# A change to a kernel

A Trainium2 kernel in Tile for eight cores. Each change is traced through the code before it is run; then its result is given, and at the end why.

## The inputs

From the reference program:

~~~python
kernel_name = 'mk_hybrid_d1_jaxref_r8_6f90a3'
~~~

The reference program's inputs, by name, type and shape, before any split over the cores:

~~~text
L0_attn_a_x: bfloat16 [4, 1024, 128]
L0_attn_a_w_attn: bfloat16 [256, 128]
L0_attn_a_b_attn: bfloat16 [256]
L0_attn_a_w_k2: bfloat16 [128, 128]
L0_attn_a_b_k2: bfloat16 [128]
L0_attn_a_w_proj: bfloat16 [128, 128]
L0_attn_a_b_proj: bfloat16 [128]
L0_attn_b_W_in: bfloat16 [128, 512]
L0_attn_b_conv_w: bfloat16 [256, 1, 4]
L0_attn_b_conv_b: bfloat16 [256]
L0_attn_b_W_x: bfloat16 [256, 96]
L0_attn_b_W_dt: bfloat16 [64, 256]
L0_attn_b_b_dt: bfloat16 [256]
L0_attn_b_A_log: bfloat16 [256, 16]
L0_attn_b_D: bfloat16 [256]
L0_attn_b_W_out: bfloat16 [256, 128]
L0_ffn_sw1: bfloat16 [128, 256]
L0_ffn_sw2: bfloat16 [128, 256]
L0_ffn_sw3: bfloat16 [256, 128]
L0_ffn_ew1: bfloat16 [8, 128, 256]
L0_ffn_ew2: bfloat16 [8, 128, 256]
L0_ffn_ew3: bfloat16 [8, 256, 128]
L0_ffn_rw: bfloat16 [128, 8]
L0_ffn_rb: bfloat16 [8]
~~~

## The kernel

This version passes the check below. Parts that the changes do not touch are left out, as marked.

~~~python
import contextlib
import numpy as np
from concourse import mybir, bass
from concourse.libnrt import PhysicalAddress
from concourse.kernels.custom_comms.operand import DstId, remote_transfer
from concourse.kernels.custom_comms.subchip_allgather import plan
A = mybir.ActivationFunctionType
O = mybir.AluOpType
BF, HF, F32, U32 = mybir.dt.bfloat16, mybir.dt.float16, mybir.dt.float32, mybir.dt.uint32
T, D = 1024, 128
LS = [256, 512, 256]
NCH = len(LS)
ST = [sum(LS[:c]) for c in range(NCH)]
# ... lines 14 to 26 left out
def kernel(tc, ins, outs):
    nc = tc.nc
    V, S, G, PE = nc.vector, nc.scalar, nc.gpsimd, nc.tensor
    i_ = lambda n: ins["L0_" + n]
    k = K()
    with contextlib.ExitStack() as st:
# ... lines 33 to 35 left out
        def sb(name, shape, dt=HF, bufs=1):
            return P.tile(shape, dt, tag=name, name=name, bufs=bufs)
# ... lines 38 to 41 left out
        def pv():
            return pt_("pv", 1)
        def ab(dt=F32):
            return pt_("ab", 2, [128, 512] if dt == F32 else [128, 1024], dt)
        def acc():
            return pt_("acc", 1)
# ... lines 48 to 51 left out
        def silu_table():
            if k.table != "silu":
                S.preload_act_table_set("silu_and_others")
                k.table = "silu"
# ... lines 56 to 60 left out
        cc = st.enter_context(tc.collective(
            replica_groups=[list(range(8))],
            shared_outs=[t[:] for t in yfull + xm + yrec + every], sems=4 * NCH))
# ... lines 64 to 83 left out
        blk = (ii[:, None] // 32 == ii[None] // 32) & (ii[:, None] % 32 < 8) & (ii[None] % 32 < 8)
# ... lines 85 to 124 left out
        yar = sb("yar", [128, 8, 8, 32])
        eau = sb("eau", [128, 8, 8, 32])
# ... lines 127 to 177 left out
        blockm = tab[:, 128:256]
# ... lines 179 to 182 left out
        idh = th[:, 0:128]
# ... lines 184 to 194 left out
        def weights():
            V.tensor_copy(selb[:], sel)
            ps = sc()
            for m in range(3):
                PE.matmul(ps[:, m // 2, (m % 2) * 256:(m % 2) * 256 + 256], lhsT=wnat[:, m, :], rhs=selb[:], start=True, stop=True)
            S.copy(wpad[:, 0:2, :].rearrange("p a b -> p (a b)"), ps[:, 0, :])
            S.copy(wpad[:, 2, :], ps[:, 1, 0:256])
        bcol = sb("bcol", [128, 2, 3], F32)
        bt = sb("bt", [128, 2], F32)
        def biases():
            ps = ab()
            for g in range(2):
                PE.matmul(ps[:, 3 * g:3 * g + 3], lhsT=selb[:, g * 128:(g + 1) * 128], rhs=bnat[:], start=(g == 0), stop=(g == 1))
            V.tensor_copy(bcol[:], ps[:, 0:6].rearrange("p (g m) -> p g m", g=2))
            V.tensor_scalar(bcol[:, :, 1], bcol[:, :, 1], row8, None, op0=O.add)
            V.tensor_scalar(bt[:], bcol[:, :, 2], 0.01 * SC, None, op0=O.mult)
# ... lines 211 to 214 left out
        def bound1():
            V.tensor_tensor(sq[:], wnat[:, 0:2, :], wnat[:, 0:2, :], op=O.mult)
            V.tensor_reduce(nr_[:], sq[:], axis=mybir.AxisListType.X, op=O.add)
            G.tensor_tensor(nr_[:], nr_[:], half[:], op=O.pow)
        def bound2():
# ... lines 220 to 224 left out
            V.scalar_tensor_tensor(nr_[:], nr_[:], 11.32, ba_[:], op0=O.mult, op1=O.add)
            V.tensor_tensor(pr_[:], nr_[:, 0:1], nr_[:, 1:2], op=O.mult)
            ps = ab()
# ... lines 228 to 231 left out
        def flag():
            k.flag = nc.values_load(k.fl[0:1, 0:1], engines=(mybir.EngineType.PE, mybir.EngineType.DVE), min_val=0, max_val=1)
        def true_max(cs):
            with tc.If(k.flag > 0):
                nm = sb("nm", [128, 8, 32], HF)
                mrow = sb("mrow", [128, 8], F32)
                V.memset(nm[:], 0.0)
                for t in range(ST[cs[0]] // 128, (ST[cs[-1]] + LS[cs[-1]]) // 128):
                    ts = slice(t * 128, t * 128 + 128)
                    for h in range(8):
                        g, j = h // 4, h % 4
                        rows = slice(32 * j, 32 * j + 8)
                        ps = sc()
                        pf = ps[:].rearrange("p a b -> p (a b)")
                        for o in range(0, (t + 1) * 128, 512):
                            w = min(512, (t + 1) * 128 - o)
                            PE.matmul(pf[:, o:o + w], lhsT=qT[rows, g, ts], rhs=kT[rows, g, o:o + w], start=True, stop=True, tile_position=(32 * j, 0))
                        V.scalar_tensor_tensor(pf[:, ts], strict, -1e30, pf[:, ts], op0=O.mult, op1=O.add)
                        V.tensor_reduce(mrow[:, h:h + 1], pf[:, 0:(t + 1) * 128], axis=mybir.AxisListType.X, op=O.max)
                    V.tensor_scalar(nm[:, :, 8], mrow[:], -1.0, None, op0=O.mult)
                    pt = ab(HF)
                    for g in range(2):
                        PE.transpose(pt[:, g * 128:(g + 1) * 128], nm[:, 4 * g:4 * g + 4, :].rearrange("p j i -> p (j i)"), idh)
                    V.tensor_tensor(qT[:, :, ts], qT[:, :, ts], pt[:, 0:256].rearrange("p (g t) -> p g t", g=2), op=O.add)
        xn = sb("xn", [128, 8, D])
        xnT = sb("xnT", [128, T + 1])
        qT = sb("qT", [128, 2, T])
        kT = sb("kT", [128, 2, T])
        qaT = sb("qaT", [128, 2, T])
        kaT = sb("kaT", [128, 2, T])
        katok = sb("katok", [128, 8, 256])
        vsh = sb("vsh", [128, 8, 64])
        k.S = None
# ... lines 265 to 267 left out
        def xstats(lo, hi):
            a, b = lo // 128, hi // 128
            for t in range(a, b):
                V.bn_stats(xst[:, t, :], xt[:, t, :])
            for t in range(a, b):
                V.bn_aggr(xmv[:, t, :], xst[:, t, :])
            rstd(xmv[:, a:b], xve[:, a:b], b - a)
        def xapply(lo, hi):
            a, n = lo // 128, (hi - lo) // 128
            ps = ab(HF)
            for t in range(a, a + n):
                V.tensor_scalar(xn[:, t, :], xt[:, t, :], xmv[:, t, 0:1], xve[:, t:t + 1], op0=O.subtract, op1=O.mult)
            for t in range(n):
                PE.transpose(ps[:, t * 128:(t + 1) * 128], xn[:, a + t, :], idh)
            V.tensor_copy(xnT[:, lo:hi], ps[:, 0:hi - lo])
        def qk(lo, hi):
            w = hi - lo
            for g in range(2):
                gs = slice(g * 128, g * 128 + 128)
                p1 = ab()
                PE.matmul(p1[:, 0:w], lhsT=wpad[:, 0, gs], rhs=xnT[:, lo:hi], start=True, stop=True)
                V.tensor_scalar(qT[:, g, lo:hi], p1[:, 0:w], bcol[:, g, 0:1], None, op0=O.add)
                p1 = ab()
                PE.matmul(p1[:, 0:w], lhsT=wpad[:, 1, gs], rhs=xnT[:, lo:hi], start=True, stop=True)
                S.activation(kT[:, g, lo:hi], p1[:, 0:w], A.Identity, bias=bcol[:, g, 1:2])
        def vproj(lo, hi):
            ps = ab()
            a, n = lo // 128, (hi - lo) // 128
            for t in range(n):
                PE.matmul(ps[:, t * 64:(t + 1) * 64], lhsT=xnT[:, lo + t * 128:lo + t * 128 + 128], rhs=vsel[:], start=(t == 0), stop=(t == n - 1))
            V.tensor_copy(vaug[:, a:a + n, :, 0:8], ps[:, 0:n * 64].rearrange("p (t h i) -> p t h i", t=n, h=8))
        def qaka(lo, hi):
            w = hi - lo
            for g in range(2):
                gs = slice(g * 128, g * 128 + 128)
                V.scalar_tensor_tensor(qaT[:, g, lo:hi], qT[:, g, lo:hi], 0.02, qT[:, g, lo:hi], op0=O.mult, op1=O.min)
                p2 = ab()
                PE.matmul(p2[:, 0:w], lhsT=wpad[:, 2, gs], rhs=xnT[:, lo:hi], start=True, stop=True)
                S.activation(kaT[:, g, lo:hi], p2[:, 0:w], A.Tanh, bias=bt[:, g:g + 1], scale=0.01 * SC)
                V.tensor_scalar(kaT[:, g, lo:hi], kaT[:, g, lo:hi], 0.5 * SC, 0.5 * SC, op0=O.mult, op1=O.add)
        def vshift(ts):
            ps = ab()
            for t in ts:
                o = t * 128 + 1
                PE.matmul(ps[:, (t - ts[0]) * 64:(t - ts[0] + 1) * 64], lhsT=xnT[:, o:o + 128], rhs=vsel[:], start=(t == ts[0]), stop=(t == ts[-1]))
            n = len(ts)
            V.tensor_copy(vsh[:, ts[0]:ts[0] + n, :], ps[:, 0:n * 64].rearrange("p (t f) -> p t f", t=n))
        def katoks(lo, hi):
            a, n = lo // 128, (hi - lo) // 128
            for g in range(2):
                ps = ab(HF)
                for t in range(n):
                    PE.transpose(ps[:, t * 128:(t + 1) * 128], kaT[:, g, lo + t * 128:lo + t * 128 + 128], idh)
                V.tensor_copy(katok[:, a:a + n, g * 128:(g + 1) * 128], ps[:, 0:n * 128].rearrange("p (t f) -> p t f", t=n))
        class Attn:
            def __init__(self, c):
                self.c, self.kb0, self.L, self.s0 = c, ST[c] // 128, LS[c], ST[c]
                kb0 = self.kb0
                if LS[c] == 512:
# ... lines 327 to 329 left out
                self.work = [(g, pk) for g in range(2) for pk in packs]
                self.i = 0
                self.pend = []
                self.y = [None, None]
                self.done = [False, False]
            def score(self):
                c, L, s0 = self.c, self.L, self.s0
                g, pk = self.work[self.i]
                self.i += 1
                off, segs = 0, []
                for kb, dq in pk:
                    segs.append((kb, dq, off, L - 128 * dq))
                    off += L - 128 * dq
                pts = []
                for jp in range(2):
                    s_ = sc()
                    pt = sb("pt", [128, 2, 512], BF, 4)
# ... lines 347 to 353 stand in the diff
                    for kb, dq, o, w in segs:
                        if kb >= self.kb0:
                            G.affine_select(out=pt[:, :, o:o + 128], in_=pt[:, :, o:o + 128], pattern=[[0, 2], [1, 128]],
                                            compare_op=O.is_ge, fill=0.0, base=0, channel_multiplier=-1)
                    pts.append(pt)
                self.pend.append((g, pts, segs))
            def pvmm(self):
                g, pts, segs = self.pend.pop(0)
                first = self.y[g] is None
                if first:
                    self.y[g] = pv()
                last = self.kb0 + 2 if self.L == 512 else self.kb0 + 1
                for kb, dq, o, w in segs:
                    for j in range(4):
                        PE.matmul(self.y[g][32 * j:32 * j + 32, 128 * dq:self.L], lhsT=vaug[:, kb, 4 * g + j, :], rhs=pts[j // 2][:, j % 2, o:o + w],
                                  start=first, stop=(kb == last), tile_position=(0, 32 * j))
                    first = False
                if segs[-1][0] == last:
                    self.finish(g)
            def step(self, n=1):
                if k.table == "silu":
                    exp_table()
                for _ in range(n):
                    if self.i < len(self.work):
                        self.score()
                        if len(self.pend) > 1:
# ... lines 380 to 385 stand in the diff
                V.tensor_copy(ysb[:, 0:L], self.y[g][:, 0:L])
                ytp = ab()
                for t in range(n):
                    PE.transpose(ytp[:, t * 128:(t + 1) * 128], ysb[:, t * 128:(t + 1) * 128], idf)
                rec = sb("rec", [128, 4, 4], F32, 2)
                yt4 = ytp[:, 0:L].rearrange("p (t j i) -> p t j i", t=n, j=4)
                V.reciprocal(rec[:, 0:n], yt4[:, :, :, 8])
                tsl = slice(kb0, kb0 + n)
# ... lines 394 to 449 stand in the diff
        wpp = sb("wpp", [128, 4, 128], BF)
        bprh = sb("bprh", [1, D], BF)
        fl_ = lambda t: t[:].rearrange("p t d -> p (t d)")
        def proj(c):
            n = LS[c] // 256
            cc.wait_inc(cc.sems[c], 16, acquire=[yfull[c][:]], expected_ns=2500)
            ps = ab()
            for t in range(n):
                o = ps[:, t * 128:(t + 1) * 128]
                PE.matmul(o, lhsT=ones[:, 0:128], rhs=bprh[:], start=(t == 0), stop=False)
                for s in range(2):
# ... lines 461 to 497 stand in the diff
                for t in range(n):
                    o = lg[:, t * 8:t * 8 + 8]
                    PE.matmul(o, lhsT=self.xT[:, t * 128:(t + 1) * 128], rhs=rw[:], start=(t == 0), stop=False)
                    PE.matmul(o, lhsT=ones[:, 0:128], rhs=rb[:], start=False, stop=(t == n - 1))
                lgs, mx, mi, mf, gd, gw, g1, g2 = [sb(nm, [128, 2, w], dt, 2) for nm, w, dt in (
                    ("lgs", 8, F32), ("mx", 8, F32), ("mi", 8, U32), ("mf", 2, F32), ("gd", 1, F32), ("gw", 2, F32), ("g1", 8, F32), ("g2", 8, F32))]
                gt = self.gt = sb("gt", [128, 2, 8], HF, 2)
# ... lines 505 to 522 stand in the diff
                per = 512 // (2 * N)
                es = list(es)
                if self.big:
                    per *= 2
                for i in range(0, len(es), per):
                    blk = es[i:i + per]
                    w = 2 * N * len(blk)
                    s_ = sc() if self.big else ab()
                    sf = s_[:].rearrange("p a b -> p (a b)") if self.big else s_[:]
                    for q, e in enumerate(blk):
# ... lines 533 to 548 stand in the diff
                da = acc()
                pend = []
                per = 512 // N
                def down():
                    e, hh = pend.pop(0)
                    for h in range(2):
                        for t in range(n):
                            PE.matmul(da[:, t * 128:(t + 1) * 128], lhsT=hh[:, h * N + t * 128:h * N + (t + 1) * 128], rhs=w3[:, e, h, :],
                                      start=(e == 8 and h == 0 and t == 0), stop=(e == 7 and h == 1 and t == n - 1))
                def gate(e0):
                    s_ = ab()
                    for e in range(per):
                        for t in range(n):
                            o = e * N + t * 128
                            PE.matmul(s_[:, o:o + 128], lhsT=gt[:, t, e0 + e:e0 + e + 1].to_broadcast([128, 128]), rhs=idh,
                                      start=(o == 0), stop=(o == 384))
                    V.tensor_tensor(xg[:, e0:e0 + per, 0:N], s_[:].rearrange("p (b c) -> p b c", b=per), xT[:, 0:N].unsqueeze(1).to_broadcast([128, per, N]), op=O.mult)
                todo = list(range(0, 8, per))
                for e in EXP:
                    xr = xT[:, 0:N] if e == 8 else xg[:, e, 0:N]
                    s_ = ab()
                    for h in range(2):
                        PE.matmul(s_[:, h * N:(h + 1) * N], lhsT=w2[:, e, h * 128:(h + 1) * 128], rhs=xr, start=True, stop=True)
                    hh = sb("hh", [128, 512], HF, 3)
                    V.tensor_tensor(hh[:, 0:2 * N], self.sl[:, e, 0:2 * N], s_[:, 0:2 * N], op=O.mult)
                    pend.append((e, hh))
                    if e == 8:
                        gate(todo.pop(0))
                        if todo:
                            gate(todo.pop(0))
                    elif todo and e % 2 == 0:
# ... lines 580 to 587 stand in the diff
        tl2 = lambda c: [(x3[c][:, t, :], x4[c][:, t, :]) for t in range(LS[c] // 256)]
        wk = sb("wk", [128, 2, 4, D])
        cbf = sb("cbf", [128, 2], F32)
        na = sb("na", [128, 16], F32)
        dd = sb("dd", [128, 128])
        dcf = sb("dcf", [128, 1], F32)
        k.h = None
        def late_consts():
            V.tensor_copy(idb[:], idh)
            wpz = sb("wpz", [128, 4, 4, 32], BF)
            G.memset(wpz[:], 0.0)
            G.tensor_copy(wpz[:, :, :, 0:8], wpn[:].rearrange("p (s j i) -> p s j i", s=4, j=4))
            ps = ab(BF)
            for s in range(4):
                PE.transpose(ps[:, s * 128:(s + 1) * 128], wpz[:, s].rearrange("p j i -> p (j i)"), idb[:])
            V.tensor_copy(wpp[:].rearrange("p s d -> p (s d)"), ps[:, 0:512])
            bpr2 = sb("bpr2", [1, D], F32)
            G.tensor_scalar(bpr2[:], bpr[:], 2.0, None, op0=O.mult)
            G.tensor_copy(bprh[:], bpr2[:])
        def late_consts2():
            G.memset(xm[0][:, 0:4], 0.0)
            S.activation(na[:], alog[:], A.Exp)
            G.tensor_scalar(na[:], na[:], -1.0, None, op0=O.mult)
            for o in range(2):
                for q in range(4):
                    G.tensor_tensor(wk[:, o, q, :], winx[:, o, :], cwb[:, o, :, q], op=O.mult)
            G.tensor_copy(cbf[:], cb[:])
            G.tensor_copy(dcf[:], dcol[:])
# ... lines 616 to 622 stand in the diff
                self.c, self.L = c, LS[c]
            def head(self):
                c, L = self.c, self.L
                cc.wait_inc(cc.sems[NCH + c], 16, acquire=[xm[c][:]], expected_ns=2500)
                silu_table()
                xc = self.xc = sb("xc", [128, 2, 512], HF, 2)
                for o in range(2):
                    s_ = ab()
# ... lines 631 to 636 stand in the diff
                S.activation(self.zs[:, 0:L], zp[:, 0:L], A.Silu)
                if c + 1 < NCH:
                    V.tensor_copy(xm[c + 1][:, 0:4], xm[c][:, L:L + 4])
# ... lines 640 to 645 stand in the diff
                nc.sync.dma_start(out=scr[:, :], in_=xds[64:96, 0:L])
                self.bcs = []
                for q in range(4):
                    bc = sb("bc", [128, 2, 4, 512], HF, 2)
# ... lines 650 to 657 stand in the diff
                t1 = sb("t1", [128, 512], F32)
                self.delta = delta = sb("delta", [128, 512], F32, 2)
                exp_table()
# ... lines 661 to 705 stand in the diff
                ym = sb("ym", [128, 512], HF, 2)
                V.tensor_tensor(ym[:, 0:L], self.yp[:, 0:L], self.zs[:, 0:L], op=O.mult)
                send(2 * NCH + c, lambda d: ym[:, d * (L // 2):(d + 1) * (L // 2)], lambda s: yrec[c][:, s])
        def mamba_out(c):
            n = LS[c] // 256
            cc.wait_inc(cc.sems[2 * NCH + c], 16, acquire=[yrec[c][:]], expected_ns=2500)
            ps = ab()
            for t in range(n):
                for s in range(2):
                    PE.matmul(ps[:, t * 128:(t + 1) * 128], lhsT=yrec[c][:, s, t * 128:(t + 1) * 128], rhs=wo[:, s, :], start=(t == 0 and s == 0), stop=(t == n - 1 and s == 1))
            V.tensor_tensor(fl_(x3[c]), ps[:, 0:n * 128], fl_(x2[c]), op=O.add)
        def bcast(c):
            cc.remote_dma_broadcast_einops(every[c][:], fl_(x4[c]), remote_sem=cc.sems[3 * NCH + c], repeat="R p f -> S p R f")
        def store(c):
            n = LS[c] // 256
            cc.wait_inc(cc.sems[3 * NCH + c], 16, acquire=[every[c][:]], expected_ns=3000)
            ev = every[c][:].rearrange("p (b r) (t d) -> p b r t d", b=4, t=n)
            ov = outs[0][:, ST[c]:ST[c] + LS[c], :].rearrange("b (r t p) d -> p b r t d", r=2, t=n)
# ... lines 724 to 829 stand in the diff
~~~

## The check

Each version is built for the chip and then run in the instruction-level simulator with its race detector on. The run must end, and the outputs must be finite and agree with the reference within bounds. A version can fail by a data race, a semaphore race, a deadlock, NaN or inf, wrong values, a read of memory that it has not written, or a refusal by the build. The simulator fills memory that was never written with NaN and refuses most reads of bytes that still belong to an earlier tile. Tile gives a tile its slot at its first write; tiles of one tag take their slots in the order in which the code first writes them, while other ready work may be reordered; a deadlock over slots is found when the kernel is built.

## Change 1, to the kernel above

~~~diff
--- before.py
+++ after.py
@@ -347,7 +347,7 @@
                     for kb, dq, o, w in segs:
                         for jj in range(2):
                             j = 2 * jp + jj
-                            rows = slice(32 * j, 32 * j + 9)
+                            rows = slice(32 * j, 32 * j + 32)
                             PE.matmul(s_[:, jj, o:o + w], lhsT=kT[rows, g, kb * 128:kb * 128 + 128],
                                       rhs=qT[rows, g, s0 + 128 * dq:s0 + L], start=True, stop=True, tile_position=(32 * j, 0))
                     S.activation(pt[:, :, 0:off], s_[:, :, 0:off], A.Exp, scale=SC)
@@ -380,6 +380,10 @@
                             self.pvmm()
                     elif self.pend:
                         self.pvmm()
+            def gen(self):
+                while self.i < len(self.work) or self.pend:
+                    self.step(1)
+                    yield
             def finish(self, g):
                 kb0, L, n = self.kb0, self.L, self.L // 128
                 ysb = sb("ysb", [128, 512], F32, 2)
@@ -394,56 +398,61 @@
                 V.tensor_tensor(yar[:, tsl, 4 * g:4 * g + 4, 0:8], yt4[:, :, :, 0:8], rec[:, 0:n].unsqueeze(3).to_broadcast([128, n, 4, 8]), op=O.mult)
                 V.tensor_tensor(eau[:, tsl, 4 * g:4 * g + 4, 0:8], vsh[:, tsl].rearrange("p t (h i) -> p t h i", h=8)[:, :, 4 * g:4 * g + 4],
                                 yar[:, tsl, 4 * g:4 * g + 4, 0:8], op=O.subtract)
-        def ma_scores(t0):
-            ma = sb("w4", [128, 4, 512], HF, 4)[:].rearrange("p j (a q) -> p j a q", q=128)
-            for jp in range(2):
+        def ma_gen(c):
+            LO = LS[c] // 2
+            ysend = sb(f"ysend{c}", [128, 2, 2, LO], HF, 1)
+            mas = {}
+            def scores(tp, jp):
+                if jp == 0:
+                    mas[tp] = sb("w4", [128, 4, 512], HF, 4)[:].rearrange("p j (a q) -> p j a q", q=128)
                 s_ = sc()
                 for tt in range(2):
-                    ts = slice((t0 + tt) * 128, (t0 + tt) * 128 + 128)
+                    t = ST[c] // 128 + 2 * tp + tt
+                    ts = slice(t * 128, t * 128 + 128)
                     for g in range(2):
                         for jj in range(2):
                             rows = slice(32 * (2 * jp + jj), 32 * (2 * jp + jj) + 8)
                             PE.matmul(s_[:, jj, tt * 256 + g * 128:tt * 256 + g * 128 + 128], lhsT=kaT[rows, g, ts], rhs=qaT[rows, g, ts],
                                       start=True, stop=True, tile_position=(rows.start, 0))
-                V.tensor_tensor(ma[:, 2 * jp:2 * jp + 2].rearrange("p j a q -> p (j a) q"), s_[:].rearrange("p j (a q) -> p (j a) q", q=128),
+                V.tensor_tensor(mas[tp][:, 2 * jp:2 * jp + 2].rearrange("p j a q -> p (j a) q"), s_[:].rearrange("p j (a q) -> p (j a) q", q=128),
                                 strict.unsqueeze(1).to_broadcast([128, 8, 128]), op=O.mult)
-            return ma
-        def ma_out(c, tp, ma, ysend):
-            yT = acc()
-            LO = LS[c] // 2
-            for tt in range(2):
-                t = ST[c] // 128 + 2 * tp + tt
-                ts = slice(t * 128, t * 128 + 128)
-                sn = None
-                if t < 7:
-                    sp = ab()
+            for tp in range(LS[c] // 256):
+                scores(tp, 0)
+                yield
+                scores(tp, 1)
+                yield
+                yT = acc()
+                ma = mas[tp]
+                for tt in range(2):
+                    t = ST[c] // 128 + 2 * tp + tt
+                    ts = slice(t * 128, t * 128 + 128)
+                    sn = None
+                    if t < 7:
+                        sp = ab()
+                        for g in range(2):
+                            so = sp[:, g * 128:g * 128 + 128]
+                            PE.matmul(so, lhsT=katok[:, t, g * 128:g * 128 + 128], rhs=eau[:, t, 4 * g:4 * g + 4, :].rearrange("p j i -> p (j i)"), start=(g == 0), stop=(g == 1 and k.S is None))
+                            if k.S is not None:
+                                PE.matmul(so, lhsT=idh, rhs=k.S[:, g, :], start=False, stop=(g == 1))
+                        sn = sb("Sst", [128, 2, 128], HF, 3)
+                        V.tensor_tensor(sn[:], sp[:, 0:256].rearrange("p (g f) -> p g f", g=2), blockm.unsqueeze(1).to_broadcast([128, 2, 128]), op=O.mult)
                     for g in range(2):
-                        so = sp[:, g * 128:g * 128 + 128]
-                        PE.matmul(so, lhsT=katok[:, t, g * 128:g * 128 + 128], rhs=eau[:, t, 4 * g:4 * g + 4, :].rearrange("p j i -> p (j i)"), start=(g == 0), stop=(g == 1 and k.S is None))
-                        if k.S is not None:
-                            PE.matmul(so, lhsT=idh, rhs=k.S[:, g, :], start=False, stop=(g == 1))
-                    sn = sb("Sst", [128, 2, 128], HF, 3)
-                    V.tensor_tensor(sn[:], sp[:, 0:256].rearrange("p (g f) -> p g f", g=2), blockm.unsqueeze(1).to_broadcast([128, 2, 128]), op=O.mult)
-                for g in range(2):
-                    yo = yT[:, g * 256 + tt * 128:g * 256 + tt * 128 + 128]
-                    PE.matmul(yo, lhsT=yar[:, t, 4 * g:4 * g + 4, :].rearrange("p j i -> p (j i)"), rhs=idh, start=(tt == 0 and g == 0), stop=False)
+                        yo = yT[:, g * 256 + tt * 128:g * 256 + tt * 128 + 128]
+                        PE.matmul(yo, lhsT=yar[:, t, 4 * g:4 * g + 4, :].rearrange("p j i -> p (j i)"), rhs=idh, start=(tt == 0 and g == 0), stop=False)
+                        for j in range(4):
+                            PE.matmul(yo[32 * j:32 * j + 32], lhsT=eau[:, t, 4 * g + j, :], rhs=ma[:, j, tt * 2 + g, :], start=False, stop=(tt == 1 and g == 1 and t == 0), tile_position=(0, 32 * j))
                     if k.S is not None:
-                        PE.matmul(yo, lhsT=k.S[:, g, :], rhs=qaT[:, g, ts], start=False, stop=False)
-                    for j in range(4):
-                        PE.matmul(yo[32 * j:32 * j + 32], lhsT=eau[:, t, 4 * g + j, :], rhs=ma[:, j, tt * 2 + g, :], start=False, stop=(tt == 1 and g == 1), tile_position=(0, 32 * j))
-                if sn is not None:
-                    k.S = sn
-            if LO == 128:
-                for h in range(2):
-                    V.tensor_copy(ysend[:, h], yT[:].rearrange("p (g h t) -> p h g t", g=2, h=2)[:, h])
-            else:
-                V.tensor_copy(ysend[:, tp], yT[:].rearrange("p (g t) -> p g t", g=2))
-        def ma_all(c, mid=None):
-            ysend = sb(f"ysend{c}", [128, 2, 2, LS[c] // 2], HF, 1)
-            for tp in range(LS[c] // 256):
-                ma_out(c, tp, ma_scores(ST[c] // 128 + 2 * tp), ysend)
-                if mid:
-                    mid()
+                        for g in range(2):
+                            yo = yT[:, g * 256 + tt * 128:g * 256 + tt * 128 + 128]
+                            PE.matmul(yo, lhsT=k.S[:, g, :], rhs=qaT[:, g, ts], start=False, stop=(tt == 1 and g == 1))
+                    if sn is not None:
+                        k.S = sn
+                    yield
+                if LO == 128:
+                    V.tensor_copy(ysend[:].rearrange("p h g t -> p g h t"), yT[:].rearrange("p (g h t) -> p g h t", g=2, h=2))
+                else:
+                    V.tensor_copy(ysend[:, tp], yT[:].rearrange("p (g t) -> p g t", g=2))
+                yield
             send(c, lambda d: ysend[:, d], lambda s: yfull[c][:, s])
         x1, x2, x3 = [[sb(f"x{i}_{c}", [128, LS[c] // 256, D], F32) for c in range(NCH)] for i in (1, 2, 3)]
         x4 = [sb(f"x4_{c}", [128, LS[c] // 256, D], BF) for c in range(NCH)]
@@ -461,37 +470,37 @@
                     for g in range(2):
                         PE.matmul(o, lhsT=yfull[c][:, s, g, t * 128:(t + 1) * 128], rhs=wpp[:, 2 * s + g, :], start=False, stop=(t == n - 1 and s == 1 and g == 1))
             V.tensor_tensor(fl_(x1[c]), ps[:, 0:n * 128], fl_(xo[c]), op=O.add)
-        def normT(tiles, name):
+        def normT(tiles, xT):
             n = len(tiles)
             xf = sb("xf", [128, 2, D], HF, 2)
-            stt = sb("stt", [128, 8, 6], F32, 3)
-            mv = sb("mv", [128, 8, 2], F32, 3)
-            ve = sb("ve", [128, 8], F32, 3)
+            stt = sb("stt", [128, 2, 6], F32, 3)
+            mv = sb("mv", [128, 2, 2], F32, 3)
+            ve = sb("ve", [128, 2], F32, 3)
             for t, x_ in enumerate(tiles):
                 V.bn_stats(stt[:, t, :], x_)
             for t in range(n):
                 V.bn_aggr(mv[:, t, :], stt[:, t, :])
             rstd(mv, ve, n)
+            yield
             for t, x_ in enumerate(tiles):
                 V.tensor_scalar(xf[:, t, :], x_, mv[:, t, 0:1], ve[:, t:t + 1], op0=O.subtract, op1=O.mult)
             ps = ab(HF)
             for t in range(n):
                 PE.transpose(ps[:, t * 128:(t + 1) * 128], xf[:, t, :], idh)
-            xT = sb(name, [128, 256], HF, 2)
+            yield
             V.tensor_copy(xT[:, 0:n * 128], ps[:, 0:n * 128])
-            return xT
         EXP = [8] + list(range(8))
         class FFN:
             def __init__(self, tiles, big=False):
                 self.tiles, self.n, self.N, self.big = tiles, len(tiles), 128 * len(tiles), big
-                self.xT = normT([t[0] for t in tiles], "xT")
+                self.xT = sb("xT", [128, 256], HF, 2)
+            def gen(self):
+                yield from normT([t[0] for t in self.tiles], self.xT)
                 self.sl = sb("sl", [128, 9, 512], HF, 1)
-            def run(self):
-                self.a([8])
-                self.gates()
-                self.a(range(0, 4))
-                self.a(range(4, 8))
-                self.b()
+                yield from self.a([8])
+                yield from self.gates()
+                yield from self.a(range(2, 8))
+                yield from self.b()
             def gates(self):
                 n = self.n
                 lg = ab()
@@ -505,18 +514,24 @@
                 V.tensor_copy(lgs[:, 0:n], lg[:, 0:n * 8].rearrange("p (t e) -> p t e", t=n))
                 for t in range(n):
                     V.max(mx[:, t, :], lgs[:, t, :])
+                V.tensor_tensor(gd[:, 0:n], mx[:, 0:n, 0:1], mx[:, 0:n, 1:2], op=O.subtract)
+                self.a1(range(0, 2))
+                silu_table()
+                S.activation(gd[:, 0:n], gd[:, 0:n], A.Tanh, scale=0.5)
                 for t in range(n):
                     V.max_index(mi[:, t, :], mx[:, t, :], lgs[:, t, :])
-                V.tensor_tensor(gd[:, 0:n], mx[:, 0:n, 0:1], mx[:, 0:n, 1:2], op=O.subtract)
                 V.tensor_copy(mf[:, 0:n], mi[:, 0:n, 0:2])
-                silu_table()
-                S.activation(gd[:, 0:n], gd[:, 0:n], A.Tanh, scale=0.5)
+                yield
                 V.tensor_scalar(gw[:, 0:n, 0:1], gd[:, 0:n], 0.5, 0.5, op0=O.mult, op1=O.add)
                 V.tensor_scalar(gw[:, 0:n, 1:2], gd[:, 0:n], -0.5, 0.5, op0=O.mult, op1=O.add)
                 for t in range(n):
                     V.tensor_scalar(g1[:, t, :], iota8, mf[:, t, 0:1], gw[:, t, 0:1], op0=O.is_equal, op1=O.mult)
                     V.tensor_scalar(g2[:, t, :], iota8, mf[:, t, 1:2], gw[:, t, 1:2], op0=O.is_equal, op1=O.mult)
                 V.tensor_tensor(gt[:, 0:n], g1[:, 0:n], g2[:, 0:n], op=O.add)
+                yield
+            def a1(self, es):
+                for _ in self.a(es):
+                    pass
             def a(self, es):
                 silu_table()
                 N = self.N
@@ -533,16 +548,12 @@
                         for h in range(2):
                             o = (2 * q + h) * N
                             PE.matmul(sf[:, o:o + N], lhsT=w1[:, e, h * 128:(h + 1) * 128], rhs=self.xT[:, 0:N], start=True, stop=True)
-                    if blk[0] == 8:
-                        so = self.sl[:, 8, 0:w]
-                    elif N == 256:
+                    if N == 256 or blk[0] == 8:
                         so = self.sl[:].rearrange("p a b -> p (a b)")[:, blk[0] * 512:blk[0] * 512 + w]
+                        S.activation(so, sf[:, 0:w], A.Silu)
                     else:
-                        so = self.sl[:, blk[0]:blk[0] + len(blk), 0:256]
-                        sf = sf[:, 0:w].rearrange("p (a b) -> p a b", a=len(blk))
-                        S.activation(so, sf, A.Silu)
-                        continue
-                    S.activation(so, sf[:, 0:w], A.Silu)
+                        S.activation(self.sl[:, blk[0]:blk[0] + len(blk), 0:256], sf[:, 0:w].rearrange("p (a b) -> p a b", a=len(blk)), A.Silu)
+                    yield
             def b(self):
                 N, n, xT, gt = self.N, self.n, self.xT, self.gt
                 xg = sb("xg", [128, 8, 256], HF, 1)
@@ -580,8 +591,10 @@
                         gate(todo.pop(0))
                     if len(pend) > 1:
                         down()
+                    yield
                 while pend:
                     down()
+                yield
                 for t, (xi, xo_) in enumerate(self.tiles):
                     V.tensor_tensor(xo_, da[:, t * 128:(t + 1) * 128], xi, op=O.add)
         tl1 = lambda c: [(x1[c][:, t, :], x2[c][:, t, :]) for t in range(LS[c] // 256)]
@@ -616,7 +629,8 @@
             G.tensor_scalar(dd[:], idf, dcf[:, 0:1], None, op0=O.mult)
         def mamba_in(c):
             LO = LS[c] // 2
-            xT = normT([x2[c][:, t, :] for t in range(LO // 128)], "xT2")
+            xT = sb("xT2", [128, 256], HF, 2)
+            yield from normT([x2[c][:, t, :] for t in range(LO // 128)], xT)
             send(NCH + c, lambda d: xT[:, 0:LO], lambda s: xm[c][:, 4 + s * LO:4 + (s + 1) * LO])
         class Mamba:
             def __init__(self, c):
@@ -631,6 +645,7 @@
                     for q in range(4):
                         PE.matmul(s_[:, 0:L], lhsT=wk[:, o, q, :], rhs=xm[c][:, 1 + q:1 + q + L], start=(q == 0), stop=(q == 3))
                     S.activation(xc[:, o, 0:L], s_[:, 0:L], A.Silu, bias=cbf[:, o:o + 1])
+                    yield
                 zp = ab()
                 PE.matmul(zp[:, 0:L], lhsT=winz[:], rhs=xm[c][:, 4:4 + L], start=True, stop=True)
                 self.zs = sb("zs", [128, 512], HF, 2)
@@ -640,6 +655,7 @@
                 xd = ab()
                 for o in range(2):
                     PE.matmul(xd[0:96, 0:L], lhsT=wx[:, o, :], rhs=xc[:, o, 0:L], start=(o == 0), stop=(o == 1))
+                yield
                 xds = self.xds = sb("xds", [96, 512], HF, 2)
                 V.tensor_copy(xds[:, 0:L], xd[0:96, 0:L])
                 scr = DR.tile([32, L], HF, tag=f"scr{c}", name=f"scr{c}")
@@ -650,8 +666,6 @@
                     for w in range(2):
                         nc.sync.dma_start(out=bc[:, w, :, 0:L], in_=scr[16 * w + 4 * q:16 * w + 4 * q + 4, :].unsqueeze(0).to_broadcast([128, 4, L]))
                     self.bcs.append(bc)
-            def softplus(self):
-                xc, xds, L = self.xc, self.xds, self.L
                 dl = ab()
                 PE.matmul(dl[:, 0:L], lhsT=bdt[:], rhs=ones[:, 0:L], start=True, stop=False)
                 PE.matmul(dl[:, 0:L], lhsT=wdt[:], rhs=xds[0:64, 0:L], start=False, stop=True)
@@ -661,45 +675,60 @@
                 S.activation(t1[:, 0:L], dl[:, 0:L], A.Abs)
                 S.activation(t1[:, 0:L], t1[:, 0:L], A.Exp, scale=-1.0)
                 S.activation(t1[:, 0:L], t1[:, 0:L], A.Ln, bias=1.0)
+                yield
                 V.scalar_tensor_tensor(delta[:, 0:L], dl[:, 0:L], 0.0, t1[:, 0:L], op0=O.max, op1=O.add)
                 self.u = sb("u", [128, 512], HF, 2)
                 V.tensor_tensor(self.u[:, 0:L], delta[:, 0:L], xc[:, 0, 0:L], op=O.mult)
                 self.hn = sb("hn", [128, 16], HF, 2)
-                self.yp, self.hcs, self.dAs = None, [], []
-            def decay(self, qs=range(4)):
+                self.yp, self.hcs, self.dAs, self.bbs = None, [], [], []
+            def decay(self, q):
                 exp_table()
                 L = self.L
                 per = 512 // L
-                for q in qs:
-                    if q % per == 0:
-                        w4 = sb("w4", [128, 4, 512], HF, 4)[:].rearrange("p a b -> p (a b)")[:, 0:4 * per * L].rearrange("p (a b) -> p a b", b=L)
-                    dA = w4[:, q % per * 4:q % per * 4 + 4]
-                    for n in range(4):
-                        S.activation(dA[:, n, 0:L], self.delta[:, 0:L], A.Exp, scale=na[:, 4 * q + n:4 * q + n + 1])
-                    self.dAs.append(dA)
-            def quad(self, q):
+                if q % per == 0:
+                    self.w4 = sb("w4", [128, 4, 512], HF, 4)[:].rearrange("p a b -> p (a b)")[:, 0:4 * per * L].rearrange("p (a b) -> p a b", b=L)
+                dA = self.w4[:, q % per * 4:q % per * 4 + 4]
+                for n in range(4):
+                    S.activation(dA[:, n], self.delta[:, 0:L], A.Exp, scale=na[:, 4 * q + n:4 * q + n + 1])
+                self.dAs.append(dA)
+            def drive(self, q):
                 L, bc = self.L, self.bcs[q]
-                dA, bb = self.dAs[q], sb("bb", [128, 4, 512], HF, 2)
-                hc = hs = sb("hs", [128, 4, 512], HF, 4)
+                bb = sb("bb", [128, 4, 512], HF, 2)
                 w = 512 // L
                 for n in range(0, 4, w):
                     G.tensor_tensor(bb[:, n:n + w, 0:L], bc[:, 0, n:n + w, 0:L], self.u[:, 0:L].unsqueeze(1).to_broadcast([128, w, L]), op=O.mult)
-                for n in range(4):
-                    V.tensor_tensor_scan(hs[:, n, 0:L], dA[:, n, 0:L], bb[:, n, 0:L], 0.0 if k.h is None else k.h[:, 4 * q + n:4 * q + n + 1], O.mult, O.add)
-                V.tensor_copy(self.hn[:, 4 * q:4 * q + 4], hs[:, :, L - 1])
-                for n in range(0, 2, w):
-                    G.tensor_tensor(hc[:, n:n + w, 0:L], hs[:, n:n + w, 0:L], bc[:, 1, n:n + w, 0:L], op=O.mult)
-                V.tensor_tensor(hc[:, 2:4, 0:L], hs[:, 2:4, 0:L], bc[:, 1, 2:4, 0:L], op=O.mult)
-                self.hcs.append(hc)
+                self.bbs.append(bb)
+            def scans(self):
+                L = self.L
+                w = 512 // L
+                self.drive(0)
+                for q in range(4):
+                    if q < 3:
+                        self.drive(q + 1)
+                    hs, bc = sb("hs", [128, 4, 512], HF, 4), self.bcs[q]
+                    for n in range(4):
+                        V.tensor_tensor_scan(hs[:, n, 0:L], self.dAs[q][:, n], self.bbs[q][:, n, 0:L], 0.0 if k.h is None else k.h[:, 4 * q + n:4 * q + n + 1], O.mult, O.add)
+                        yield
+                    V.tensor_copy(self.hn[:, 4 * q:4 * q + 4], hs[:, :, L - 1])
+                    last = q == 3
+                    if not last:
+                        for n in range(0, 2, w):
+                            G.tensor_tensor(hs[:, n:n + w, 0:L], hs[:, n:n + w, 0:L], bc[:, 1, n:n + w, 0:L], op=O.mult)
+                    n0 = 0 if last else 2
+                    V.tensor_tensor(hs[:, n0:4, 0:L], hs[:, n0:4, 0:L], bc[:, 1, n0:4, 0:L], op=O.mult)
+                    self.hcs.append(hs)
+                    if self.c > 0 and q > 0:
+                        self.ysum(q - 1)
+                    yield
             def ysum(self, q):
                 L = self.L
                 if self.yp is None:
-                    self.yp = acc()
+                    self.yp = pv() if self.c > 0 else acc()
                     PE.matmul(self.yp[:, 0:L], lhsT=dd[:], rhs=self.xc[:, 0, 0:L], start=True, stop=False)
                 for n in range(4):
                     PE.matmul(self.yp[:, 0:L], lhsT=idh, rhs=self.hcs[q][:, n, 0:L], start=False, stop=(q == 3 and n == 3))
             def tail(self):
-                for q in range(4):
+                for q in range(4) if self.c == 0 else [3]:
                     self.ysum(q)
                 k.h = self.hn
                 c, L = self.c, self.L
@@ -724,106 +753,128 @@
             for r_ in range(2):
                 for t in range(n):
                     (nc.sync if r_ else nc.scalar).dma_start(out=ov[:, :, r_, t], in_=ev[:, :, r_, t])
+        def along(main, *side, n=None):
+            while n is None or n > 0:
+                if next(main, k) is k:
+                    return
+                for g, m in side:
+                    take(g, m)
+                n = None if n is None else n - 1
+        def take(g, n):
+            for _ in range(n):
+                next(g, k)
         R = [(0, 256), (256, 768), (768, 1024)]
         ET = mybir.EngineType
-        with tc.manual_schedule(engines={ET.Activation}):
-            with tc.manual_schedule(engines={ET.DVE, ET.PE, ET.Pool}):
-                G.memset(xnT[:, T:T + 1], 0.0)
-                xstats(*R[0])
-                weights()
-                xapply(*R[0])
-                bound1()
-                biases()
-                bound2()
-                qk(*R[0])
-                flag()
-                xstats(256, 1024)
-                AT = [Attn(c) for c in range(NCH)]
-                M = [Mamba(c) for c in range(NCH)]
-                true_max([0])
-                AT[0].score()
-                xapply(*R[1])
-                vproj(*R[0])
-                AT[0].score()
-                vshift([0, 1])
-                qaka(*R[0])
-                xapply(*R[2])
-                AT[0].pvmm()
-                katoks(*R[0])
-                AT[0].pvmm()
-                qk(*R[1])
-                qk(*R[2])
-                true_max([1, 2])
-            AT[1].step(1)
+        with tc.manual_schedule(engines={ET.Activation, ET.DVE, ET.PE, ET.Pool}):
+            G.memset(xnT[:, T:T + 1], 0.0)
+            xstats(*R[0])
+            weights()
+            xapply(*R[0])
+            bound1()
+            biases()
+            bound2()
+            qk(*R[0])
+            flag()
+            xstats(256, 1024)
+            AT = [Attn(c) for c in range(NCH)]
+            M = [Mamba(c) for c in range(NCH)]
+            true_max([0])
+            AT[0].score()
+            xapply(*R[1])
+            vproj(*R[0])
+            AT[0].score()
+            qaka(*R[0])
+            AT[0].pvmm()
+            vshift([0, 1])
+            qk(*R[1])
+            katoks(*R[0])
+            AT[0].pvmm()
+            xapply(*R[2])
+            qk(*R[2])
+            true_max([1, 2])
+            a1, a2 = AT[1].gen(), AT[2].gen()
+            take(a1, 1)
+            late_consts()
             vproj(*R[1])
-            late_consts()
-            ma_all(0, lambda: AT[1].step(2))
-            with tc.high_priority(offset=300):
-                proj(0)
-                f = FFN(tl1(0))
+            m0 = ma_gen(0)
+            take(m0, 1)
+            take(a1, 1)
+            along(m0, (a1, 1), n=3)
+            along(m0)
             vproj(*R[2])
+            vshift([2, 3, 4, 5, 6, 7])
+            take(a1, 1)
             late_consts2()
-            AT[1].step(2)
             qaka(*R[1])
+            take(a1, 1)
+            proj(0)
+            f = FFN(tl1(0)).gen()
+            take(f, 2)
             qaka(*R[2])
-            with tc.high_priority(offset=300):
-                f.run()
-            vshift([2, 3, 4, 5, 6, 7])
+            take(f, 6)
+            along(f, (a1, 1), n=5)
             katoks(*R[1])
+            along(f, (a1, 1))
+            along(a1)
+            i0 = mamba_in(0)
+            take(i0, 1)
             katoks(*R[2])
-            AT[1].step(2)
-            with tc.high_priority(offset=300):
-                mamba_in(0)
-            AT[1].step(20)
-            with tc.high_priority(offset=300):
-                M[0].head()
-                M[0].softplus()
-            M[0].decay()
-            M[0].quad(0)
-            M[0].quad(1)
-            ma_all(1)
-            AT[2].step(2)
-            M[0].quad(2)
-            M[0].quad(3)
-            with tc.high_priority(offset=300):
-                proj(1)
-                f = FFN(tl1(1))
-                f.run()
+            along(i0)
+            m1 = ma_gen(1)
+            take(a2, 1)
+            take(m1, 2)
+            take(a2, 1)
+            take(m1, 2)
+            h = M[0].head()
+            along(h, (m1, 1))
+            for q in range(4):
+                M[0].decay(q)
+            s0 = M[0].scans()
+            along(m1, (s0, 1))
+            along(a2, (s0, 2), n=2)
+            proj(1)
+            f = FFN(tl1(1)).gen()
+            along(f, (s0, 1), n=11)
+            along(s0)
+            along(f, (a2, 1))
+            along(mamba_in(1), (a2, 1))
             M[0].tail()
-            with tc.high_priority(offset=300):
-                mamba_in(1)
-            AT[2].step(20)
-            ma_all(2)
-            with tc.high_priority(offset=300):
-                M[1].head()
-                M[1].softplus()
-            M[1].decay()
+            along(a2)
+            h = M[1].head()
+            m2 = ma_gen(2)
+            take(m2, 2)
+            along(h, (m2, 1))
+            along(m2)
+            M[1].decay(0)
+            M[1].decay(1)
+            s1 = M[1].scans()
+            take(s1, 2)
+            proj(2)
+            mamba_out(0)
+            f = FFN(tl1(2) + tl2(0), big=True).gen()
+            along(f, (s1, 1), n=8)
+            M[1].decay(2)
+            M[1].decay(3)
+            along(f, (s1, 1))
+            along(mamba_in(2), (s1, 1))
+            bcast(0)
+            along(s1)
+            M[1].tail()
+            along(M[2].head())
             for q in range(4):
-                M[1].quad(q)
-            with tc.high_priority(offset=300):
-                proj(2)
-                mamba_out(0)
-                f = FFN(tl1(2) + tl2(0), big=True)
-                f.run()
-                mamba_in(2)
-            M[1].tail()
-            bcast(0)
-            with tc.high_priority(offset=300):
-                M[2].head()
-                M[2].softplus()
-            M[2].decay()
+                M[2].decay(q)
             store(0)
-            for q in range(4):
-                M[2].quad(q)
-            with tc.high_priority(offset=300):
-                mamba_out(1)
-                f = FFN(tl2(1), big=True)
-                f.run()
+            s2 = M[2].scans()
+            take(s2, 4)
+            mamba_out(1)
+            f = FFN(tl2(1), big=True).gen()
+            along(f, (s2, 2), n=8)
+            along(s2)
             M[2].tail()
+            along(f)
             bcast(1)
             store(1)
             mamba_out(2)
-            f = FFN(tl2(2), big=True)
-            f.run()
+            along(FFN(tl2(2), big=True).gen())
             bcast(2)
             store(2)
~~~

### Trace

**1. Hunks in order.**
- Score matmul: row slice of `kT` and `qT` goes from 9 to 32.
- `Attn.gen` is added, one `step` per yield.
- `ma_scores`, `ma_out` and `ma_all` become generator `ma_gen`: tags `w4`, `Sst`, `acc`, `sc`, `ab`; the `k.S` matmuls move last.
- `normT` yields and fills a given `xT`; `stt`, `mv`, `ve` shrink to two tiles.
- FFN becomes generators: `a([8])`, `a1(range(0, 2))` in `gates`, `a(range(2, 8))`, `b`; `da` in `acc` spans yields.
- Mamba: `softplus` joins `head`; `decay(q)`, `drive`, `scans`; `yp` in `pv` for c > 0.
- Main program: all four engines are scheduled by hand, with `along` and `take`; several calls change places, `vshift` and `katoks` among them.

**2. Wider score rows.** Do rows 9 to 31 hold finite zeros? The projections write all 128 partitions of `qT[:, g, lo:hi]` and `kT[:, g, lo:hi]`, so the bytes are written. Their padding comes from `sel`, whose construction is left out. Inside `true_max`, `nm` is memset to 0.0 and only column 8 is filled. The rows begin at 32j with `tile_position=(32 * j, 0)`, and a 32-row strip is what the Trainium skill's tensor page calls a tile of the array. No unwritten byte appears here.

**3. `ma_gen` flags.** For t=0, `k.S` is None, so there is no state matmul; `sn` becomes `k.S`. For tt=1, `k.S` is set and the last matmul is the `k.S` one with `stop=(tt == 1 and g == 1)`. The only `start` in the bank is tt=0, g=0, over all 128 partitions. Later matmuls overwrite on clear bits or add on set bits, as the skill's PSUM page states. For t=7, `sn` is None and the old state is still used. The sums match.

**4. `acc` and `pv`, one slot each judging by `pt_("acc", 1)`.** Does any holder meet a second one? `m0` runs out before `f` starts; `m1` runs out before `proj(1)`; `M[0].tail()` takes `acc` after f(1) has ended; `m2` runs after that tail. For c > 0, `self.yp = pv()` is first reached at q=1 in s1, after `along(a2)`. M[2] follows `M[1].tail()`. No two live holders overlap.

**5. `w4` and `dAs`.** m1 needs two tiles and M[0] two, with `bufs` 4. M[1] with L=512 takes one per q. `take(s1, 2)` plus eight trips gives ten yields, which is exactly q=0 and q=1 at five each; `dAs[2]` is first indexed after `M[1].decay(2)`. That count closes. `bb` has two slots: `drive(q + 1)` comes after the scans of q-1 have read theirs.

**6. Activation table.** `a` calls `silu_table()` once, then yields. Can a side generator load exp in between? For f(0), two plus six takes cover normT (2), `a([8])` (1), gates (2) and three blocks, with no side using ACT inside the six. For f(1), n=11 is 2+1+2+6 with scans as the side, which use no ACT. For the big f, n=8 is 2+1+2+3. The table stays right.

**7. Moved `vshift([0, 1])`.** The old order was `AT[0].score()`, `vshift([0, 1])`, `qaka(*R[0])`, ..., `AT[0].pvmm()`. The new order is `AT[0].score()`, `qaka(*R[0])`, `AT[0].pvmm()`, `vshift([0, 1])`. Does the first `pvmm` read `vsh`?

It ends with `if segs[-1][0] == last: self.finish(g)`, and `last = self.kb0 + 1 = 1` for chunk 0. The pack list is partly left out, but AT[0] gets only two `score` and two `pvmm` calls in either version and never a `step`. `work` runs over g in range(2) and packs, so both heads' groups can be finished only if there is one pack per g. Blocks kb=0 (256 columns) and kb=1 (128 columns) give 384, which fits 512. So the first `pvmm` is g=0, complete, and calls `finish(0)`.

`finish(0)` has `tsl = slice(0, 2)` and issues `V.tensor_tensor(eau[:, tsl, 0:4, 0:8], vsh[:, tsl]..., yar[...], op=O.subtract)`.

**8. Who wrote `vsh[:, 0:2]` by then?** `vsh = sb("vsh", [128, 8, 64])` only names the tile. The printed writer is `V.tensor_copy(vsh[:, ts[0]:ts[0] + n, :], ...)` in `vshift`, and the first `vshift` call in the new program follows this `pvmm`. `vproj` writes `vaug`, not `vsh`. Lines 265 to 267 are left out; no printed line uses them to fill `vsh`. The DVE order is fixed by `tc.manual_schedule`, so the later copy cannot move ahead; it would only be ordered after the read. The subtraction therefore takes bytes nobody wrote, and the tile has not had its first write, hence no slot from an earlier write. Had execution gone on, `eau` for heads 0 to 3 of tiles 0 and 1 would be NaN and would enter `sp` and `yT`.

**9. Remaining moves.** `vshift([2, ..., 7])` now precedes the finishes of AT[1] only if those come later: AT[1] has by then taken only a few steps, and before `take(a1, 1)` following it there were 1+1+3 steps. AT[1]'s packs are left out, so whether g=0 ends there cannot be fixed. `vshift([0, 1])` itself reads `xnT` to column 256, written by `xapply(*R[1])`. `katoks(*R[0])` follows `qaka(*R[0])`.

**10. Weighing.** One certain fault stands: `finish(0)` reads `vsh` tiles 0 and 1 before any write, on every schedule, early in the kernel. Slots, flags and tables raise nothing ahead of it. The forecast is a refusal of a read of never-written memory, with NaN as its consequence only if that read were allowed.

Verdict before the run: it reads memory that it has not written, or goes out of bounds (chance of passing: 4 in 100).

### Result

The version read memory that it had not written, or went out of bounds.

~~~text
concourse.bass_interp.WorkerFailure: Worker process crashed during simulation: 1 (exit code 1), 2 (exit code 1), 3 (exit code 1), 4 (exit code 1), 5 (exit code 1), 6 (exit code 1), 7 (exit code 1), 8 (exit code 1)
Worker 1 raised RuntimeError: Attempt to read data for sbuf tensor vsh_214 (id: 65) accessed memory that's uninitialized
(The other workers' errors are in this exception's `raised`, and on stderr.)
~~~

## Trying a fix

Step 7 of the trace found this fault and step 8 its missing writer: `vsh_214` in the message is the tile `vsh`, which `finish(0)` reads through `vsh[:, tsl]`. The subtraction for g=0 needs tiles 0 and 1 filled first, so `vshift([0, 1])` has to stand before the first `AT[0].pvmm()`.

~~~diff
--- before.py
+++ after.py
@@ -785,6 +785,6 @@
             AT[0].score()
             qaka(*R[0])
+            vshift([0, 1])
             AT[0].pvmm()
-            vshift([0, 1])
             qk(*R[1])
             katoks(*R[0])
~~~

`vshift([0, 1])` needs `xnT` up to column 256, and `xapply(*R[1])` already stands earlier. Its `ab` tile is copied out at once, so two slots still suffice. For AT[1], five steps make four `pvmm` calls before `vshift([2, 3, 4, 5, 6, 7])`; with likely five packs per g, its first finish comes at step six. The remaining risk is a fault later in the new interleaving that the early crash hid, in left-out helpers. That leaves passing likely. Chance of passing: 85 in 100.

The patched version passed the check.

The run confirms that the reordered pair of calls was enough for the check; it was not made on a chip. The patch cures the fault, since `vsh` tiles 0 and 1 are computed before they are read. It gives up only the later place of `vshift([0, 1])`; a place ahead of `qaka(*R[0])` would serve too. The five packs in the forecast were a guess at left-out lines, which the pass does not prove.

## Why change 1 failed

The rule, that memory never written may as a rule not be read, comes from the check. Dependencies follow the order in which the program is written, so a later copy cannot feed an earlier read. Before the change, `vshift([0, 1])` stood ahead of both `pvmm` calls of `AT[0]`.

On a chip the subtraction would take leftover SBUF bytes into `eau`, then into `sp` and `yT`: harm, though not run there.

The trace in hindsight. The forecast was right, and for the real cause; steps 7 and 8 decided it, and both hold.

The pack count in step 7 rested on the printed `score` and `pvmm` calls, since the pack list is left out; the result agrees with it. Step 9's doubt over `vshift([2, 3, 4, 5, 6, 7])` is settled for the check by the patched version, which leaves that call in place and passes.

To carry over. When a call that fills a buffer is moved past a step of a staged object, check whether that step can already run its finishing code, as `pvmm` runs `finish`, and read what that code takes.
